# A change to a kernel

A Trainium2 kernel in raw Bass. Each change is traced through the code before it is run; then its result is given, and at the end why.

## The inputs

From the reference program:

~~~python
kernel_name = 'mk_conv_preact_d2_conv_nhwc384_r4_37ca4e'
~~~

The reference program's inputs, by name, type and shape:

~~~text
x: float32 [32, 56, 56, 96]
L0_conv_qkv_w: float32 [288, 96]
L0_conv_qkv_b: float32 [288]
L0_conv_proj_w: float32 [96, 96]
L0_conv_proj_b: float32 [96]
L0_conv_rel_table: float32 [169, 12]
~~~

## The kernel

This version passes the check below. Parts that the changes do not touch are left out, as marked.

~~~python
from contextlib import ExitStack
import numpy as np
import concourse.bass as bass
from concourse import mybir
F32 = mybir.dt.float32
BF16 = mybir.dt.bfloat16
ALU = mybir.AluOpType
ACT = mybir.ActivationFunctionType
AX = mybir.AxisListType
IMAGES, SIDE, C = 32, 56, 96
WIN, SHIFT, HEADS = 7, 3, 12
L = WIN * WIN
D = C // HEADS
UNITS = SIDE // WIN
PAIRS = SIDE // WIN // 2
STEPS = UNITS * PAIRS
TOK = UNITS * L
HQ = 4
HG = HEADS // HQ
HP = HEADS // 2
HALF = HEADS // 2 * L
SC = HEADS * L
VC = 2 * (D + 1)
GRP = 3
EPS = 1e-5
TINY = 1e-36
ROWS2 = 2 * SIDE
TILES = 4
GROUPS = SIDE // (2 * TILES)
GTOK = TILES * ROWS2
ALL_UNITS = IMAGES * UNITS
ALL_STEPS = IMAGES * STEPS
ALL_GROUPS = IMAGES * GROUPS
LOADS = UNITS
LOAD_AT, FILL_AT, STATS_AT, HIGH_AT, LOW_AT = -74, -46, -45, -24, -22
QK_AT, V_AT, O_AT, TURN_O_AT, PROJ_AT, X1_AT, X1_STATS_AT = -11, 0, 6, 7, 8, 9, 11
STAGE_AT = -6
Y_AT, WIDE_AT, DEEP_AT, RATIO_AT, OUT_AT, STORE_AT = 45, 46, 47, 48, 49, 50
NORM1 = dict(aggr=-17, mean=-16, dev=-15, var=-15, root=-14, scale=-13, bias=-13, fold=-12, fold_v=-2)
NORM2 = dict(aggr=38, mean=39, dev=40, var=40, root=41, scale=42, bias=42, fold=43)
FIRST_SLOT, END_SLOT = LOAD_AT, STEPS * (IMAGES - 1) + 4 * GROUPS + STORE_AT
K_ID, K_ROLL, K_BAND, K_GRP = 0, 128, 240, 336
K_MASK = 432
K_HALF = K_MASK + 4 * L
K_WIDE = K_HALF + 2
K_COUNT = K_WIDE + ROWS2
K_N = K_COUNT + ROWS2
def shape_constants():
    k = np.zeros((128, K_N), np.float32)
    k[:, K_ID:K_ID + 128] = np.eye(128)
    for j in range(2 * SIDE):
        k[j // SIDE * SIDE + (j % SIDE + SHIFT) % SIDE, K_ROLL + j] = 1
    for c in range(C):
        k[max(0, c - 10):min(C, c + 10), K_BAND + c] = 1
        k[c // GRP * GRP:(c // GRP + 1) * GRP, K_GRP + c] = 1.0 / GRP
    place = (np.arange(SIDE) + SHIFT) % SIDE
    near = (np.abs(place[:, None] - place[None, :]) <= 2).astype(np.float32)
    for h in range(2):
        rows = slice(SIDE * h, SIDE * h + SIDE)
        k[rows, K_WIDE + SIDE * h:K_WIDE + SIDE * h + SIDE] = near
        k[rows, K_COUNT + SIDE * h:K_COUNT + SIDE * h + SIDE] = near * near.sum(0)[None, :]
    t = np.arange(L)
    region = [t // WIN >= WIN - SHIFT, t % WIN >= WIN - SHIFT]
    for last_row in range(2):
        for last_col in range(2):
            for w in range(2):
                cut = np.zeros((L, L), bool)
                if last_row:
                    cut |= region[0][:, None] != region[0][None, :]
                if last_col and w == 1:
                    cut |= region[1][:, None] != region[1][None, :]
                at = K_MASK + (2 * last_row + last_col) * L
                k[64 * w:64 * w + L, at:at + L] = np.where(cut, -100.0, 0.0)
    for h in range(2):
        k[64 * h:64 * h + L, K_HALF + h] = 1
    return k
def units(s, at):
    k = s - at
    return [k // 4] if k % 4 == 0 and 0 <= k // 4 < ALL_UNITS else []
def images(s, at):
    k = s - at
    return [k // STEPS] if k % STEPS == 0 and 0 <= k // STEPS < IMAGES else []
def group_of(k):
    m, v = divmod(k - Y_AT // 4, UNITS)
    return GROUPS * m + v if 0 <= m < IMAGES and v < GROUPS else None
def groups(s, at):
    k = s - at
    if k % 4:
        return []
    g = group_of(k // 4 + Y_AT // 4)
    return [] if g is None else [g]
def steps(j):
    return [j] if 0 <= j < ALL_STEPS else []
def build(nc, x, wT, bias_row, pT, pb_row, flipped, consts, out):
    ctx = ExitStack()
    with ctx:
        def sb(name, shape, dt=F32):
            return ctx.enter_context(nc.sbuf_tensor(name, shape, dt))
        def psum(name, shape):
            return ctx.enter_context(nc.psum_tensor(name, shape, F32))
        def signal(name):
            return ctx.enter_context(nc.semaphore(name))
        K = sb("K", [128, K_N])
        ident = K[:, K_ID:K_ID + 128]
# ... lines 105 to 110 left out
        WT = sb("WT", [C + 1, 3 * C])
        W32 = sb("W32", [C + 1, 3 * C])
        WH = sb("WH", [C + 1, 3 * C], BF16)
        WL = sb("WL", [C + 1, 3 * C], BF16)
        PT = sb("PT", [C + 1, C])
        DG = sb("DG", [C + 1, C])
        table = [sb(f"table{i}", [128, SC]) for i in range(4)]
        tok_in = [sb(f"tok_in{i}", [2 * SIDE, 4, C]) for i in range(LOADS)]
        X = [sb(f"X{i}", [C, UNITS * TOK]) for i in range(2)]
        XH = sb("XH", [C + 1, UNITS * TOK + 16], BF16)
        XL = sb("XL", [C + 1, UNITS * TOK + 16], BF16)
        qn = [[sb(f"qn{p}{i}", [C, 2 * TOK], BF16) for i in range(2)] for p in "hl"]
        kn = [[sb(f"kn{p}{i}", [C, 2 * TOK], BF16) for i in range(2)] for p in "hl"]
        QS = [sb(f"QS{i}", [128, HG, 2 * TOK + 16], BF16) for i in range(2)]
        KS = sb("KS", [128, HG, 2 * TOK], BF16)
        KE = [sb(f"KE{i}", [128, HEADS, 2 * TOK], BF16) for i in range(2)]
        V = [sb(f"V{i}", [128, UNITS, HP, 2, D + 1]) for i in range(2)]
        T = [sb(f"T{i}", [128, HEADS, 64]) for i in range(4)]
        MX = [sb(f"MX{i}", [128, HEADS]) for i in range(4)]
        P32 = [sb(f"P32{i}", [128, HEADS, L]) for i in range(3)]
        bias_raw = P32[0][:, :, :].rearrange("p h k -> p (h k)").rearrange("p (k h) -> p k h", h=HEADS)
        rden = sb("rden", [128, PAIRS * HEADS])
        O = [sb(f"O{i}", [128, PAIRS, C]) for i in range(2)]
        OT = sb("OT", [C + 1, TOK])
        X1 = [sb(f"X1{i}", [C + 1, SIDE, SIDE]) for i in range(2)]
        Y = sb("Y", [ROWS2, TILES, C])
        SQ = sb("SQ", [ROWS2, TILES, C])
        wsq = sb("wsq", [C, GTOK])
        wy2 = sb("wy2", [C, GTOK])
        rd = sb("rd", [ROWS2, TILES * C])
        dent = sb("dent", [ROWS2, TILES * C])
        numt = sb("numt", [ROWS2, TILES * C])
        tok_out = [sb(f"tok_out{i}", [ROWS2, TILES, C]) for i in range(2)]
        stats = [sb(f"stats{i}", [C, UNITS, 6]) for i in range(2)]
        mv = [sb(f"mv{i}", [C, 2]) for i in range(2)]
        g = [sb(f"g{i}", [C, 14]) for i in range(2)]
# ... lines 147 to 151 left out
        bankA, bankB, bankC = (psum(f"pM{i}", [128, 512]) for i in range(3))
# ... lines 153 to 161 left out
        stored = [signal(f"stored{i}") for i in range(2)]
        xT_made = signal("xT_made")
        x_kept = signal("x_kept")
# ... lines 165 to 170 left out
        ql_made = signal("ql_made")
        kh_made = signal("kh_made")
        kl_made = signal("kl_made")
# ... lines 174 to 180 left out
        p_made = signal("p_made")
        pv_made = signal("pv_made")
        rden_made = signal("rden_made")
        o_made = signal("o_made")
        oT_made = signal("oT_made")
        o_kept = signal("o_kept")
        proj_made = signal("proj_made")
        x1_made = signal("x1_made")
        x1_stats = signal("x1_stats")
        norm_pe = [signal("norm1_pe"), signal("norm2_pe")]
        norm_dve = [signal("norm1_dve"), signal("norm2_dve")]
        norm_act = [signal("norm1_act"), signal("norm2_act")]
        PE_LINKS, ACT_LINKS, DVE_LINKS = 3, 2, (16, 12)
        y_made = signal("y_made")
        sq_kept = signal("sq_kept")
        y_kept = signal("y_kept")
        wsq_made = signal("wsq_made")
        wsq_kept = signal("wsq_kept")
        wy_made = signal("wy_made")
# ... lines 200 to 209 left out
        def win_order(ap):
            return ap.rearrange("c (w i j) -> c i w j", w=UNITS, i=WIN)
        def image_rows(first, h2, tiles):
            rows = [(first + h2 + 2 * t + SHIFT) % SIDE for t in range(tiles)]
            cut = [t for t in range(1, tiles) if rows[t] < rows[t - 1]]
            edges = [0] + cut + [tiles]
            return [(a, b - a, rows[a]) for a, b in zip(edges[:-1], edges[1:])]
        def unit_runs(u):
            return [(h2, run) for h2 in range(2) for run in image_rows(WIN * u, h2, 4 - h2)]
        def store_runs(v):
            return [(h2, run) for h2 in range(2) for run in image_rows(2 * TILES * v, h2, TILES)]
        def loads_before(U):
            return 16 * sum(len(unit_runs(u % UNITS)) for u in range(U % LOADS, U + 1, LOADS))
        def stores_before(G):
            return 16 + 32 * sum(len(store_runs(k % GROUPS)) for k in range(G % 2, G, 2))
        scores_operands = [KS, QS[0], QS[1], KE[0], KE[1]]
        block = ctx.enter_context(nc.Block())
        @block.sync
        def _(sp):
            def load(U):
                m, u = divmod(U, UNITS)
                if U >= LOADS:
                    sp.wait_ge(xT_made, U - LOADS + 1)
                for h2, (t, n, row) in unit_runs(u):
                    src = x[m][row:row + 2 * n - 1:2, :, :].rearrange("t w c -> w t c")
                    sp.dma_start(tok_in[U % LOADS][SIDE * h2:SIDE * h2 + SIDE, t:t + n, :], src
                                 ).then_inc(loaded[U % LOADS], 16)
            def stage(S):
                b = S % 2
                sp.wait_ge(kl_made, 2 * S + 2)
                if S:
                    sp.wait_ge(staged, 16 * (3 * HG + HQ) * S)
                for r, part in enumerate((0, 0, 1)):
                    for gq in range(HG):
                        sp.dma_start(KS[r:128:4, gq, :], kn[part][b][32 * gq:32 * gq + 32, :]
                                     ).then_inc(k_stacked, 16)
                sp.wait_ge(ql_made, 2 * S + 2)
                if S >= 2:
                    sp.wait_ge(scores_made, 2 * PAIRS * (S - 1))
                for r, part in enumerate((0, 1, 0)):
                    for gq in range(HG):
                        sp.dma_start(QS[b][r:128:4, gq, 0:2 * TOK], qn[part][b][32 * gq:32 * gq + 32, :]
                                     ).then_inc(staged, 16)
                sp.wait_ge(k_stacked, 16 * 3 * HG * (S + 1))
                for i in range(HQ):
                    rows = slice(32 * i, 32 * i + 32)
                    sp.dma_start(KE[b][rows, i::HQ, :], KS[rows, :, :]).then_inc(staged, 16)
            def store(G):
                m, v = divmod(G, GROUPS)
                sp.wait_ge(out_made, G + 1)
                for h2, (t, n, row) in store_runs(v):
                    dst = out[m][row:row + 2 * n - 1:2, :, :].rearrange("t w c -> w t c")
                    at, cut = SIDE * h2, SIDE - SHIFT
                    sp.dma_start(dst[SHIFT:, :, :], tok_out[G % 2][at:at + cut, t:t + n, :]
                                 ).then_inc(stored[G % 2], 16)
                    sp.dma_start(dst[0:SHIFT, :, :], tok_out[G % 2][at + cut:at + SIDE, t:t + n, :]
                                 ).then_inc(stored[G % 2], 16)
            sp.dma_start(K[:, :], consts).then_inc(consts_in, 16)
            for U in range(UNITS):
                load(U)
            sp.dma_start(WT[0:C, :], wT).then_inc(consts_in, 16)
            sp.dma_start(WT[C:C + 1, :], bias_row).then_inc(consts_in, 16)
            sp.dma_start(PT[0:C, :], pT).then_inc(consts_in, 16)
            sp.dma_start(PT[C:C + 1, :], pb_row).then_inc(consts_in, 16)
            for i in range(2):
                sp.dma_start(tok_out[i][0:1, 0, :], pb_row).then_inc(stored[i], 16)
            sp.wait_ge(pool_fills, 1)
            for q in range(L):
                i, j = q // WIN, q % WIN
                src = flipped[WIN - 1 - i:2 * WIN - 1 - i, WIN - 1 - j:2 * WIN - 1 - j, :]
                sp.dma_start(bias_raw[q:q + 65:64, :, :].rearrange("p (i j) h -> p i (j h)", i=WIN),
                             src.rearrange("(o i) j h -> o i (j h)", o=1).broadcast_to([2, WIN, WIN * HEADS])
                             ).then_inc(bias_in, 16)
            sp.wait_ge(dve_fills, len(scores_operands))
            for s in range(FIRST_SLOT, END_SLOT + 1):
                for U in units(s, LOAD_AT):
                    if U >= UNITS:
                        load(U)
                for U in units(s, STAGE_AT - 4):
                    if U % 2:
                        stage(U // 2)
                for G in groups(s, STORE_AT):
                    store(G)
            for i in range(2):
                sp.wait_ge(stored[i], stores_before(ALL_GROUPS + (ALL_GROUPS - i) % 2))
        @block.tensor
        def _(pe):
            def turn_x(U):
                pe.wait_ge(loaded[U % LOADS], loads_before(U))
                k = (4 * U + FILL_AT - 2) // 4
                G = group_of(k)
                if G is not None:
                    pe.wait_ge(y_kept, G + 1)
                elif k >= 0:
                    pe.wait_ge(v_kept, 2 * (k + 1))
                elif U:
                    pe.wait_ge(x_kept, U)
                for t in range(4):
                    n = 2 * SIDE if t < 3 else SIDE
                    mm = pe.transpose(bankA[0:C, 2 * SIDE * t:2 * SIDE * t + n], tok_in[U % LOADS][0:n, t, :],
                                      roll[0:n, 0:n])
                mm.then_inc(xT_made, 1)
            def project(dst, col, u, done):
                xs = slice(TOK * u, TOK * u + TOK)
                pe.matmul(dst[0:C, 0:TOK], WH[:, col:col + C], XH[:, xs], start=True, stop=False)
                pe.matmul(dst[0:C, 0:TOK], WH[:, col:col + C], XL[:, xs], start=False, stop=False)
                pe.matmul(dst[0:C, 0:TOK], WL[:, col:col + C], XH[:, xs], start=False, stop=True
                          ).then_inc(done, 1)
            def qk(U):
                m, u = divmod(U, UNITS)
                if u == 0:
                    pe.wait_ge(norm_dve[0], DVE_LINKS[0] * m + 14)
                pe.wait_ge(xl_made, U + 1)
                if U >= 5:
                    pe.wait_ge(x1_made, U - 4)
                elif U:
                    pe.wait_ge(ql_made, U)
                project(bankB, 0, u, q_made)
                G = group_of(U - 4)
                if G is not None:
                    pe.wait_ge(out_made, G + 1)
                elif U:
                    pe.wait_ge(kl_made, U)
                project(bankC, C, u, k_made)
            def values(U):
                m, u = divmod(U, UNITS)
                if u == 0:
                    pe.wait_ge(norm_dve[0], DVE_LINKS[0] * m + 16)
                pe.wait_ge(xl_made, min(U + 2, ALL_UNITS) if u < UNITS - 1 else U + 1)
                if U >= 2:
                    pe.wait_ge(o_kept, U - 1)
                else:
                    pe.wait_ge(x_kept, U + 12)
                for w in range(2):
                    for p in range(PAIRS):
                        at = TOK * u + L * (2 * p + w)
                        xh, xl = XH[:, at:at + 64], XL[:, at:at + 64]
                        col = (2 * p + w) * C // 2
                        for part, (lhs, rhs) in enumerate(((xh, WH), (xh, WL), (xl, WH))):
                            for h in range(2):
                                wv = rhs[:, 2 * C:3 * C].rearrange("c (a h d) -> c a h d", h=2, d=D)
                                mm = pe.matmul(bankA[64 * h:64 * h + 64, col:col + C // 2], lhs, wv[:, :, h, :],
                                               start=(part == 0), stop=(part == 2))
                mm.then_inc(v_made, 1)
            def scores(j):
                U, p = divmod(j, PAIRS)
                u = U % UNITS
                if j % (2 * PAIRS) == 0:
# ... lines 358 to 360 left out
                Q, E = QS[u // 2 % 2], KE[u // 2 % 2]
                for w in range(2):
                    at = TOK * (u % 2) + L * (2 * p + w)
                    for gq, h0, h1 in ((0, 0, 4), (1, 4, 6), (1, 6, 8), (2, 8, 12)):
                        bank, col = divmod(h0 * L, HALF)
                        mm = pe.matmul(pS[64 * w:64 * w + 64, bank, col:col + (h1 - h0) * L],
                                       Q[:, gq, at:at + 64], E[:, h0:h1, at:at + L], start=True, stop=True)
                mm.then_inc(scores_made, 1)
            def turn_scores(j):
                pe.wait_ge(shifted, j + 1)
                if j:
                    pe.wait_ge(p_made, j)
                for h in range(HP):
                    c, at = divmod(h, HP // 2)
                    mm = pe.transpose(pP[:, c, 128 * at:128 * at + 128], T[j % 4][:, 2 * h:2 * h + 2, :], ident)
                mm.then_inc(turned, 1)
            def times_v(j):
                U, p = divmod(j, PAIRS)
                pe.wait_ge(p_made, j + 1)
                if p == 0:
                    pe.wait_ge(v_kept, 2 * U + 2)
                    if U:
                        pe.wait_ge(o_made, U)
                for h in range(HP):
                    col = VC * (HP * p + h)
                    for w in range(2):
                        mm = pe.matmul(pO[64 * w:64 * w + L, col:col + VC], P32[j % 3][:, 2 * h + w, :],
                                       V[U % 2][:, 2 * p + w, h, :, :], start=True, stop=True)
                mm.then_inc(pv_made, 1)
            def turn_o(U):
                pe.wait_ge(o_made, U + 1)
                if U + 13 < ALL_UNITS:
                    pe.wait_ge(x_kept, U + 14)
                elif group_of(U + 1) is not None:
                    pe.wait_ge(y_kept, group_of(U + 1) + 1)
                elif U + 1 < ALL_UNITS:
                    pe.wait_ge(v_kept, 2 * (U + 2))
                for p in range(PAIRS):
                    mm = pe.transpose(bankA[0:C, 128 * p:128 * p + 128], O[U % 2][:, p, :], ident)
                mm.then_inc(oT_made, 1)
            def project_o(U):
                pe.wait_ge(o_kept, U + 1)
                G = group_of(U + 1)
                if G is not None:
                    pe.wait_ge(dent_made, G + 1)
                elif U + 4 < ALL_UNITS:
                    pe.wait_ge(ql_made, U + 5)
                pe.matmul(bankB[0:C, 0:TOK], PT[:, :], OT[:, :], start=True, stop=True).then_inc(proj_made, 1)
            def norm_mean(m, which):
                pe.wait_ge(norm_dve[which], DVE_LINKS[which] * m + 1)
                wait_for_statistics_bank(m, which, "mean")
                pe.matmul(bankA[0:C, 0:1], group, mv[which][:, 0:1], start=True, stop=True
                          ).then_inc(norm_pe[which], 1)
            def norm_variance(m, which):
                pe.wait_ge(norm_dve[which], DVE_LINKS[which] * m + 4)
                wait_for_statistics_bank(m, which, "var")
                pe.matmul(bankA[0:C, 0:1], group, g[which][:, V2:V2 + 1], start=True, stop=True
                          ).then_inc(norm_pe[which], 1)
            def norm_bias(m, which):
                pe.wait_ge(norm_dve[which], DVE_LINKS[which] * m + 10)
                wait_for_statistics_bank(m, which, "bias")
                if which:
                    pe.matmul(bankA[C:C + 1, 0:C], g[1][:, NB:NB + 1], ident[0:C, 0:C], start=True, stop=True
                              ).then_inc(norm_pe[1], 1)
                else:
                    pe.matmul(bankA[C:C + 1, 0:3 * C], g[0][:, NB:NB + 1], WT[0:C, :], start=True, stop=True
                              ).then_inc(norm_pe[0], 1)
            def wait_for_statistics_bank(m, which, link):
                s = STEPS * m + (NORM1, NORM2)[which][link]
                for U in units(s, V_AT):
                    pe.wait_ge(v_kept, 2 * U + 2)
                for G in groups(s, Y_AT):
                    pe.wait_ge(y_kept, G + 1)
                for U in units(s, FILL_AT):
                    pe.wait_ge(x_kept, U + 1)
                for U in units(s, TURN_O_AT):
                    pe.wait_ge(o_kept, U + 1)
            def wait_for_statistics(s):
                for which, at, reads in ((0, NORM1, (2, 5, 12)), (1, NORM2, (2, 5, 11))):
                    for link, read in zip(("mean", "var", "bias"), reads):
                        for m in images(s - 1, at[link]):
                            pe.wait_ge(norm_dve[which], DVE_LINKS[which] * m + read)
            def normalise(G):
                m, v = divmod(G, GROUPS)
                if v == 0:
                    pe.wait_ge(norm_dve[1], DVE_LINKS[1] * m + 12)
                k = (STEPS * m + 4 * v + Y_AT) // 4
                if k < ALL_UNITS:
                    pe.wait_ge(v_kept, 2 * (k + 1))
                elif k - 2 < ALL_UNITS:
                    pe.wait_ge(o_kept, k - 1)
                else:
                    pe.wait_ge(y_kept, G)
                for t in range(TILES):
                    row = 2 * (TILES * v + t)
                    mm = pe.matmul(bankA[0:ROWS2, C * t:C * t + C], X1[m % 2][:, row:row + 2, :], DG[:, :],
                                   start=True, stop=True)
                mm.then_inc(y_made, 1)
            def wide_squares(G):
                k = STEPS * (G // GROUPS) // 4 + G % GROUPS + Y_AT // 4
                pe.wait_ge(sq_kept, G + 1)
                if k + 3 < ALL_UNITS:
                    pe.wait_ge(ql_made, k + 4)
                elif k - 2 < ALL_UNITS:
                    pe.wait_ge(x1_made, k - 1)
                else:
                    pe.wait_ge(dent_made, G)
                for t in range(TILES):
                    mm = pe.matmul(bankB[0:C, ROWS2 * t:ROWS2 * t + ROWS2], SQ[:, t, :], wide_count,
                                   start=True, stop=True)
                mm.then_inc(wsq_made, 1)
            def wide_y(G):
                k = STEPS * (G // GROUPS) // 4 + G % GROUPS + Y_AT // 4
                pe.wait_ge(y_kept, G + 1)
                if k + 3 < ALL_UNITS:
                    pe.wait_ge(kl_made, k + 4)
                else:
                    pe.wait_ge(out_made, G)
                for t in range(TILES):
                    mm = pe.matmul(bankC[0:C, ROWS2 * t:ROWS2 * t + ROWS2], Y[:, t, :], wide,
                                   start=True, stop=True)
                mm.then_inc(wy_made, 1)
            def deep_squares(G):
                pe.wait_ge(wsq_kept, G + 1)
                for t in range(TILES):
                    mm = pe.matmul(bankB[0:ROWS2, C * t:C * t + C], wsq[:, ROWS2 * t:ROWS2 * t + ROWS2], band,
                                   start=True, stop=True)
                mm.then_inc(den_made, 1)
            def deep_y(G):
                pe.wait_ge(wy2_kept, G + 1)
                for t in range(TILES):
                    mm = pe.matmul(bankC[0:ROWS2, C * t:C * t + C], wy2[:, ROWS2 * t:ROWS2 * t + ROWS2], band,
                                   start=True, stop=True)
                mm.then_inc(num_made, 1)
            def turn_x1(G):
                m, v = divmod(G, GROUPS)
                pe.wait_ge(numt_made, G + 1)
                for t in range(TILES):
                    row = 2 * (TILES * v + t)
                    mm = pe.matmul(bankC[0:ROWS2, C * t:C * t + C], X1[m % 2][0:C, row:row + 2, :],
                                   ident[0:C, 0:C], start=True, stop=True)
                mm.then_inc(x1T_made, 1)
            pe.wait_ge(consts_in, 16 * 5)
            pe.wait_ge(dve_fills, len(scores_operands) + 1)
            for s in range(FIRST_SLOT, END_SLOT + 1):
                for j in steps(s + 1):
                    scores(j)
                for j in steps(s - 3):
                    times_v(j)
                wait_for_statistics(s)
                for U in units(s, V_AT):
                    values(U)
                for G in groups(s, Y_AT):
                    normalise(G)
                for U in units(s, FILL_AT):
                    turn_x(U)
                for U in units(s, TURN_O_AT):
# ... lines 518 to 540 left out
        def _(act):
            act.preload_act_table_set("natural_log_exp_and_others")
            def keep_x(U):
                m, u = divmod(U, UNITS)
                act.wait_ge(xT_made, U + 1)
                if U >= 2 * UNITS:
                    act.wait_ge(x1_made, U - 2 * UNITS + 1)
                src = bankA[0:C, 0:TOK].rearrange("c (i w j) -> c i w j", i=WIN, w=UNITS)
                act.activation(win_order(X[m % 2][:, TOK * u:TOK * u + TOK]), src, ACT.Copy).then_inc(x_kept, 1)
            def high_qk(U):
                b, s = U // 2 % 2, slice(TOK * (U % 2), TOK * (U % 2) + TOK)
                act.wait_ge(q_made, U + 1)
                if U >= 4:
                    act.wait_ge(staged, 16 * (3 * HG + HQ) * (U // 2 - 1))
                act.activation(qn[0][b][:, s], bankB[0:C, 0:TOK], ACT.Copy).then_inc(qh_made, 1)
                act.wait_ge(k_made, U + 1)
                act.activation(kn[0][b][:, s], bankC[0:C, 0:TOK], ACT.Copy).then_inc(kh_made, 1)
            def keep_v(U):
                act.wait_ge(v_made, U + 1)
                if U >= 2:
                    act.wait_ge(pv_made, PAIRS * (U - 1))
                for h in range(2):
                    ps = slice(64 * h, 64 * h + L)
                    act.activation(V[U % 2][ps, :, :, h, 0:D],
                                   bankA[ps, 0:PAIRS * C].rearrange("p (w a d) -> p w a d", w=UNITS, d=D), ACT.Copy
                                   ).then_inc(v_kept, 1)
            def exponentials(j):
                act.wait_ge(turned, j + 1)
                if j >= 3:
                    act.wait_ge(pv_made, j - 2)
                src = pP[:, :, 0:6 * 64].rearrange("p c (a q) -> p c a q", q=64)[:, :, :, 0:L]
                act.activation(P32[j % 3][:, :, :].rearrange("p (c a) q -> p c a q", c=2), src, ACT.Exp
                               ).then_inc(p_made, 1)
            def keep_o(U):
                act.wait_ge(oT_made, U + 1)
                if U:
                    act.wait_ge(proj_made, U)
                src = bankA[0:C, :].rearrange("c (a q) -> c a q", q=64)[:, :, 0:L]
                act.activation(OT[0:C, :].rearrange("c (a q) -> c a q", q=L), src, ACT.Copy
                               ).then_inc(o_kept, 1)
            def norm_root(m, which):
                gw = g[which]
                act.wait_ge(norm_dve[which], DVE_LINKS[which] * m + 5)
                act.activation(gw[:, LN:LN + 1], gw[:, VE:VE + 1], ACT.Ln).then_inc(norm_act[which], 1)
                act.wait_ge(norm_act[which], ACT_LINKS * m + 1)
                act.activation(gw[:, R0:R0 + 1], gw[:, LN:LN + 1], ACT.Exp, scale=-0.5).then_inc(norm_act[which], 1)
            def keep_y(G):
                src = bankA[0:ROWS2, 0:TILES * C].rearrange("p (t c) -> p t c", c=C)
                act.wait_ge(y_made, G + 1)
                if G:
                    act.wait_ge(wsq_made, G)
                act.activation(SQ[:, :, :], src, ACT.Square).then_inc(sq_kept, 1)
                if G:
                    act.wait_ge(wy_made, G)
                act.activation(Y[:, :, :], src, ACT.Copy).then_inc(y_kept, 1)
            def keep_wide(G):
                act.wait_ge(wsq_made, G + 1)
                if G:
                    act.wait_ge(den_made, G)
                act.activation(wsq[:, :], bankB[0:C, 0:GTOK], ACT.Copy).then_inc(wsq_kept, 1)
                act.wait_ge(wy_made, G + 1)
                if G:
                    act.wait_ge(num_made, G)
                act.activation(wy2[:, :], bankC[0:C, 0:GTOK], ACT.Square).then_inc(wy2_kept, 1)
            def invert(G):
                act.wait_ge(den_made, G + 1)
                if G:
                    act.wait_ge(numt_made, G)
                act.activation(rd[:, :], bankB[0:ROWS2, 0:TILES * C], ACT.Ln, bias=tiny[0:ROWS2, 0:1]
                               ).then_inc(ln_made, 1)
                act.wait_ge(ln_made, G + 1)
                act.activation(rd[:, :], rd[:, :], ACT.Exp, scale=-1.0).then_inc(rd_made, 1)
            act.wait_ge(ones_ended, 1)
            act.wait_ge(dve_setup, 1)
# ... lines 615 to 636 left out
        def _(dve):
            def add_bias(j):
                U, p = divmod(j, PAIRS)
                dve.wait_ge(scores_made, j + 1)
                if j >= 4:
                    dve.wait_ge(turned, j - 3)
                tab = table[2 * (U % UNITS == UNITS - 1) + (p == PAIRS - 1)]
                dve.tensor_tensor(T[j % 4][:, :, 0:L].rearrange("p (b h) k -> p b h k", b=2),
                                  pS[:, :, 0:HALF].rearrange("p b (h k) -> p b h k", k=L),
                                  tab[:, :].rearrange("p (b h k) -> p b h k", b=2, k=L), ALU.add
                                  ).then_inc(biased, 1)
            def maximum(j):
                dve.wait_ge(biased, j + 1)
                dve.tensor_reduce(MX[j % 4][:, :], T[j % 4][:, :, 0:L],
                                  AX.X, ALU.max).then_inc(maxed, 1)
            def low_q(U):
                b, s = U // 2 % 2, slice(TOK * (U % 2), TOK * (U % 2) + TOK)
                dve.wait_ge(qh_made, U + 1)
                dve.tensor_tensor(qn[1][b][:, s], bankB[0:C, 0:TOK], qn[0][b][:, s], ALU.subtract
                                  ).then_inc(ql_made, 1)
            def low_k(U):
                b, s = U // 2 % 2, slice(TOK * (U % 2), TOK * (U % 2) + TOK)
                dve.wait_ge(kh_made, U + 1)
                dve.tensor_tensor(kn[1][b][:, s], bankC[0:C, 0:TOK], kn[0][b][:, s], ALU.subtract
                                  ).then_inc(kl_made, 1)
            got = pO[:, 0:PAIRS * HP * VC].rearrange("p (a d) -> p a d", d=D + 1)
            def invert_sums(U):
                dve.wait_ge(pv_made, PAIRS * U + PAIRS)
                if U:
                    dve.wait_ge(o_made, U)
                dve.reciprocal(rden[:, :], got[:, :, D]).then_inc(rden_made, 1)
            def divide_o(U):
                dve.wait_ge(rden_made, U + 1)
                if U >= 2:
                    dve.wait_ge(oT_made, U - 1)
                dve.tensor_tensor(O[U % 2][:, :, :].rearrange("p a (h d) -> p (a h) d", d=D), got[:, :, 0:D],
                                  rden[:, :].unsqueeze(2).broadcast_to([128, PAIRS * HEADS, D]), ALU.mult
                                  ).then_inc(o_made, 1)
            def add_residual(U):
                m, u = divmod(U, UNITS)
                dve.wait_ge(proj_made, U + 1)
                if m >= 2:
                    dve.wait_ge(x1T_made, GROUPS * (m - 2) + min(u, GROUPS - 1) + 1)
                dst = X1[m % 2][0:C, WIN * u:WIN * u + WIN, :].rearrange("c i (w j) -> c i w j", j=WIN)
                src = bankB[0:C, 0:TOK].rearrange("c (w i j) -> c i w j", w=UNITS, i=WIN)
                dve.tensor_tensor(dst, src, win_order(X[m % 2][:, TOK * u:TOK * u + TOK]), ALU.add
                                  ).then_inc(x1_made, 1)
            def stats_of_x1(U):
                m, u = divmod(U, UNITS)
                dve.wait_ge(x1_made, U + 1)
                dve.bn_stats(stats[1][:, u, :],
                             X1[m % 2][0:C, WIN * u:WIN * u + WIN, :].rearrange("c i w -> c (i w)")
                             ).then_inc(x1_stats, 1)
            def stats_of_x(U):
                m, u = divmod(U, UNITS)
                dve.wait_ge(x_kept, U + 1)
                dve.bn_stats(stats[0][:, u, :], X[m % 2][:, TOK * u:TOK * u + TOK]).then_inc(x_stats, 1)
            def norm_link(m, which, k, ins):
                ins.then_inc(norm_dve[which], 1)
                dve.wait_ge(norm_dve[which], DVE_LINKS[which] * m + k)
            def norm_mean(m, which):
                dve.wait_ge((x_stats, x1_stats)[which], UNITS * (m + 1))
                norm_link(m, which, 1, dve.bn_aggr(mv[which][:, :], stats[which][:, :, :].rearrange("c u s -> c (u s)")))
            def norm_deviation(m, which):
                gw, mw = g[which], mv[which]
                dve.wait_ge(norm_pe[which], PE_LINKS * m + 1)
                norm_link(m, which, 2, dve.tensor_copy(gw[:, MEAN:MEAN + 1], bankA[0:C, 0:1]))
                norm_link(m, which, 3, dve.tensor_tensor(gw[:, DEV:DEV + 1], mw[:, 0:1], gw[:, MEAN:MEAN + 1],
                                                         ALU.subtract))
                norm_link(m, which, 4, dve.scalar_tensor_tensor(
                    out=gw[:, V2:V2 + 1], in0=gw[:, DEV:DEV + 1], scalar=gw[:, DEV:DEV + 1], in1=mw[:, 1:2],
                    op0=ALU.mult, op1=ALU.add))
            def norm_variance(m, which):
                dve.wait_ge(norm_pe[which], PE_LINKS * m + 2)
                norm_link(m, which, 5, dve.tensor_scalar(g[which][:, VE:VE + 1], bankA[0:C, 0:1], EPS,
                                                         None, ALU.add))
            def norm_scale(m, which):
                gw = g[which]
                def col(i):
                    return gw[:, i:i + 1]
# ... lines 717 to 725 left out
            def fold_qk(m):
                qk = slice(0, 2 * C)
                dve.wait_ge(norm_pe[0], PE_LINKS * m + 3)
                norm_link(m, 0, 12, dve.tensor_tensor(W32[C:C + 1, :], bankA[C:C + 1, 0:3 * C], WT[C:C + 1, :],
                                                      ALU.add))
                if m:
                    dve.wait_ge(k_made, UNITS * m)
                norm_link(m, 0, 13, dve.tensor_copy(WH[:, qk], W32[:, qk]))
                norm_link(m, 0, 14, dve.tensor_tensor(WL[:, qk], W32[:, qk], WH[:, qk], ALU.subtract))
            def fold_v(m):
                of_v = slice(2 * C, 3 * C)
                if m:
                    dve.wait_ge(v_made, UNITS * m)
                norm_link(m, 0, 15, dve.tensor_copy(WH[:, of_v], W32[:, of_v]))
                norm_link(m, 0, 16, dve.tensor_tensor(WL[:, of_v], W32[:, of_v], WH[:, of_v], ALU.subtract))
            def fold_norm2(m):
                dve.wait_ge(norm_pe[1], PE_LINKS * m + 3)
                if m:
                    dve.wait_ge(y_made, GROUPS * m)
                norm_link(m, 1, 11, dve.tensor_copy(DG[C:C + 1, :], bankA[C:C + 1, 0:C]))
                norm_link(m, 1, 12, dve.tensor_scalar(DG[0:C, :], ident[0:C, 0:C], g[1][:, RS:RS + 1], None, ALU.mult))
            def scale_squares(G):
                dve.wait_ge(rd_made, G + 1)
                if G:
                    dve.wait_ge(ratio_made, G)
                dve.scalar_tensor_tensor(out=dent[:, :], in0=bankB[0:ROWS2, 0:TILES * C], scalar=TINY,
                                         in1=rd[:, :], op0=ALU.add, op1=ALU.mult).then_inc(dent_made, 1)
            def scale_boxes(G):
                dve.wait_ge(num_made, G + 1)
                if G:
                    dve.wait_ge(out_made, G)
                dve.scalar_tensor_tensor(out=numt[:, :], in0=bankC[0:ROWS2, 0:TILES * C], scalar=TINY,
                                         in1=rd[:, :], op0=ALU.add, op1=ALU.mult).then_inc(numt_made, 1)
            def ratio(G):
                dve.wait_ge(dent_made, G + 1)
                dve.wait_ge(numt_made, G + 1)
                dve.scalar_tensor_tensor(out=numt[:, :], in0=dent[:, :], scalar=-2.0, in1=numt[:, :],
                                         op0=ALU.add, op1=ALU.mult).then_inc(ratio_made, 1)
            def result(G):
                dve.wait_ge(x1T_made, G + 1)
                dve.wait_ge(ratio_made, G + 1)
                dve.wait_ge(stored[G % 2], stores_before(G))
                dve.tensor_tensor(tok_out[G % 2][:, :, :].rearrange("p t c -> p (t c)"),
                                  bankC[0:ROWS2, 0:TILES * C], numt[:, :], ALU.subtract).then_inc(out_made, 1)
            def setup_link(k, ins):
                ins.then_inc(dve_setup, 1)
                dve.wait_ge(dve_setup, k)
            def make_tables():
                dve.wait_ge(bias_in, 16 * L)
                setup_link(5, dve.tensor_copy(table[0][:, :].rearrange("p (h k) -> p h k", h=HEADS),
                                              bias_raw[:, :, :].rearrange("p k h -> p h k")))
                for i, t in enumerate((3, 2, 1, 0)):
                    mask = K[:, K_MASK + L * t:K_MASK + L * t + L].unsqueeze(1).broadcast_to([128, HEADS, L])
                    setup_link(6 + i, dve.tensor_tensor(
                        table[t][:, :].rearrange("p (h k) -> p h k", h=HEADS),
                        table[0][:, :].rearrange("p (h k) -> p h k", h=HEADS), mask, ALU.add))
            for t in scores_operands:
                dve.memset(t[tuple([slice(None)] * len(t.shape))], 0.0).then_inc(dve_fills, 1)
            dve.memset(pO[:, :], 1.0).then_inc(dve_fills, 1)
            dve.wait_ge(consts_in, 16 * 5)
# ... lines 786 to 846 left out
        def _(pool):
            def high_x(U):
                m, u = divmod(U, UNITS)
                s = slice(TOK * u, TOK * u + TOK)
                pool.wait_ge(x_kept, U + 1)
                if m:
                    pool.wait_ge(v_made, U - UNITS + 1)
                pool.tensor_copy(XH[0:C, s], X[m % 2][:, s]).then_inc(xh_made, 1)
            def low_x(U):
                m, u = divmod(U, UNITS)
                s = slice(TOK * u, TOK * u + TOK)
                pool.wait_ge(xh_made, U + 1)
                pool.tensor_tensor(XL[0:C, s], X[m % 2][:, s], XH[0:C, s], ALU.subtract).then_inc(xl_made, 1)
            def shift(j):
                pool.wait_ge(maxed, j + 1)
                t = T[j % 4][:, :, 0:L]
                pool.tensor_tensor(t, t, MX[j % 4][:, :].unsqueeze(2).broadcast_to([128, HEADS, L]),
                                   ALU.subtract).then_inc(shifted, 1)
            zero = [P32[0], XL, V[0], V[1], T[0], T[1], T[2], T[3], O[0], O[1]]
            one = [XH, OT, X1[0], X1[1]]
            for t in zero:
                pool.memset(t[tuple([slice(None)] * len(t.shape))], 0.0).then_inc(pool_fills, 1)
            for t in one:
                pool.memset(t[tuple([slice(None)] * len(t.shape))], 1.0).then_inc(pool_fills, 1)
            pool.wait_ge(pool_fills, len(zero) + len(one))
            pool.memset(XH[0:C, UNITS * TOK:], 0.0).then_inc(ones_ended, 1)
            for s in range(FIRST_SLOT, END_SLOT + 1):
                for j in steps(s + 1):
                    shift(j)
                for U in units(s, HIGH_AT):
                    high_x(U)
                for U in units(s, LOW_AT):
                    low_x(U)
def kernel(x, L0_conv_qkv_w, L0_conv_qkv_b, L0_conv_proj_w, L0_conv_proj_b, L0_conv_rel_table):
    import concourse.bacc as bacc
    from concourse.bass_utils import run_bass_kernel_spmd
    side = 2 * WIN - 1
    arrays = {
        "x": np.ascontiguousarray(x),
        "wT": np.ascontiguousarray(np.asarray(L0_conv_qkv_w).T),
        "bias_row": np.ascontiguousarray(np.asarray(L0_conv_qkv_b).reshape(1, 3 * C)),
        "pT": np.ascontiguousarray(np.asarray(L0_conv_proj_w).T),
        "pb_row": np.ascontiguousarray(np.asarray(L0_conv_proj_b).reshape(1, C)),
        "flipped": np.ascontiguousarray(np.asarray(L0_conv_rel_table).reshape(side, side, HEADS)[::-1, ::-1]),
        "consts": shape_constants(),
    }
    nc = bacc.Bacc("TRN2", target_bir_lowering=False, num_devices=1)
    args = [nc.dram_tensor(k, a.shape, mybir.dt.from_np(a.dtype), kind="ExternalInput").ap()
            for k, a in arrays.items()]
    out = nc.dram_tensor("out", (IMAGES, SIDE, SIDE, C), F32, kind="ExternalOutput").ap()
    build(nc, *args, out)
    r = run_bass_kernel_spmd(nc, [arrays], core_ids=[0])
    return r.results[0]["out"]
~~~

## The check

Each version is built for the chip and then run in the instruction-level simulator with its race detector on. The run must end, and the outputs must be finite and agree with the reference within bounds. A version can fail by a data race, a semaphore race, a deadlock, NaN or inf, wrong values, a read of memory that it has not written, or a refusal by the build. The simulator fills memory that was never written with NaN and refuses most reads of bytes that still belong to an earlier tile. The race detector takes semaphore waits and drains, with what follows from them, as order. Queue order serves between TensorE's matmuls and transposes, except in the row-tile case below; on another engine it does not order a compute instruction's write after an earlier compute instruction's read, whatever the distance. It also counts as data races, when nothing orders them, two engines on one PSUM bank and 32-partition quadrant, reads included; two matmuls from different row tiles of one tiling mode into one bank and quadrant; and two Pool instructions in which different Q7 cores both read or both write the same 16 partitions, the cores being counted from each operand's start partition. A wait on an engine's compute instruction covers its earlier compute instructions. Most reads of SBUF or PSUM bytes last written under another tensor's name are refused, padding included.

## Change 1, to the kernel above

~~~diff
--- before.py
+++ after.py
@@ -32,11 +32,12 @@
 ALL_STEPS = IMAGES * STEPS
 ALL_GROUPS = IMAGES * GROUPS
 LOADS = UNITS
-LOAD_AT, FILL_AT, STATS_AT, HIGH_AT, LOW_AT = -74, -46, -45, -24, -22
-QK_AT, V_AT, O_AT, TURN_O_AT, PROJ_AT, X1_AT, X1_STATS_AT = -11, 0, 6, 7, 8, 9, 11
-STAGE_AT = -6
+LOAD_AT, FILL_AT, STATS_AT, HIGH_AT, LOW_AT = -78, -50, -49, -28, -26
+QK_AT, V_AT, O_AT, TURN_O_AT, PROJ_AT, X1_AT, X1_STATS_AT = -15, 0, 6, 7, 8, 9, 11
+STAGE_AT = -10
+QK_AHEAD, X_AHEAD = (1 - QK_AT) // 4, (2 - FILL_AT) // 4
 Y_AT, WIDE_AT, DEEP_AT, RATIO_AT, OUT_AT, STORE_AT = 45, 46, 47, 48, 49, 50
-NORM1 = dict(aggr=-17, mean=-16, dev=-15, var=-15, root=-14, scale=-13, bias=-13, fold=-12, fold_v=-2)
+NORM1 = dict(aggr=-21, mean=-20, dev=-19, var=-19, root=-18, scale=-17, bias=-17, fold=-16, fold_v=-2)
 NORM2 = dict(aggr=38, mean=39, dev=40, var=40, root=41, scale=42, bias=42, fold=43)
 FIRST_SLOT, END_SLOT = LOAD_AT, STEPS * (IMAGES - 1) + 4 * GROUPS + STORE_AT
 K_ID, K_ROLL, K_BAND, K_GRP = 0, 128, 240, 336
@@ -53,7 +54,7 @@
     for c in range(C):
         k[max(0, c - 10):min(C, c + 10), K_BAND + c] = 1
         k[c // GRP * GRP:(c // GRP + 1) * GRP, K_GRP + c] = 1.0 / GRP
-    place = (np.arange(SIDE) + SHIFT) % SIDE
+    place = np.arange(SIDE)
     near = (np.abs(place[:, None] - place[None, :]) <= 2).astype(np.float32)
     for h in range(2):
         rows = slice(SIDE * h, SIDE * h + SIDE)
@@ -132,7 +133,7 @@
         rden = sb("rden", [128, PAIRS * HEADS])
         O = [sb(f"O{i}", [128, PAIRS, C]) for i in range(2)]
         OT = sb("OT", [C + 1, TOK])
-        X1 = [sb(f"X1{i}", [C + 1, SIDE, SIDE]) for i in range(2)]
+        X1 = [sb(f"X1{i}", [C + 1, SIDE * SIDE + 8]) for i in range(2)]
         Y = sb("Y", [ROWS2, TILES, C])
         SQ = sb("SQ", [ROWS2, TILES, C])
         wsq = sb("wsq", [C, GTOK])
@@ -187,6 +188,7 @@
         proj_made = signal("proj_made")
         x1_made = signal("x1_made")
         x1_stats = signal("x1_stats")
+        wrapped = signal("wrapped")
         norm_pe = [signal("norm1_pe"), signal("norm2_pe")]
         norm_dve = [signal("norm1_dve"), signal("norm2_dve")]
         norm_act = [signal("norm1_act"), signal("norm2_act")]
@@ -221,7 +223,7 @@
         def loads_before(U):
             return 16 * sum(len(unit_runs(u % UNITS)) for u in range(U % LOADS, U + 1, LOADS))
         def stores_before(G):
-            return 16 + 32 * sum(len(store_runs(k % GROUPS)) for k in range(G % 2, G, 2))
+            return 16 + 16 * sum(len(store_runs(k % GROUPS)) for k in range(G % 2, G, 2))
         scores_operands = [KS, QS[0], QS[1], KE[0], KE[1]]
         block = ctx.enter_context(nc.Block())
         @block.sync
@@ -259,10 +261,7 @@
                 sp.wait_ge(out_made, G + 1)
                 for h2, (t, n, row) in store_runs(v):
                     dst = out[m][row:row + 2 * n - 1:2, :, :].rearrange("t w c -> w t c")
-                    at, cut = SIDE * h2, SIDE - SHIFT
-                    sp.dma_start(dst[SHIFT:, :, :], tok_out[G % 2][at:at + cut, t:t + n, :]
-                                 ).then_inc(stored[G % 2], 16)
-                    sp.dma_start(dst[0:SHIFT, :, :], tok_out[G % 2][at + cut:at + SIDE, t:t + n, :]
+                    sp.dma_start(dst, tok_out[G % 2][SIDE * h2:SIDE * h2 + SIDE, t:t + n, :]
                                  ).then_inc(stored[G % 2], 16)
             sp.dma_start(K[:, :], consts).then_inc(consts_in, 16)
             for U in range(UNITS):
@@ -296,7 +295,7 @@
         def _(pe):
             def turn_x(U):
                 pe.wait_ge(loaded[U % LOADS], loads_before(U))
-                k = (4 * U + FILL_AT - 2) // 4
+                k = U - X_AHEAD
                 G = group_of(k)
                 if G is not None:
                     pe.wait_ge(y_kept, G + 1)
@@ -320,12 +319,12 @@
                 if u == 0:
                     pe.wait_ge(norm_dve[0], DVE_LINKS[0] * m + 14)
                 pe.wait_ge(xl_made, U + 1)
-                if U >= 5:
-                    pe.wait_ge(x1_made, U - 4)
+                if U >= QK_AHEAD + 2:
+                    pe.wait_ge(x1_made, U - QK_AHEAD - 1)
                 elif U:
                     pe.wait_ge(ql_made, U)
                 project(bankB, 0, u, q_made)
-                G = group_of(U - 4)
+                G = group_of(U - QK_AHEAD - 1)
                 if G is not None:
                     pe.wait_ge(out_made, G + 1)
                 elif U:
@@ -339,7 +338,7 @@
                 if U >= 2:
                     pe.wait_ge(o_kept, U - 1)
                 else:
-                    pe.wait_ge(x_kept, U + 12)
+                    pe.wait_ge(x_kept, U + X_AHEAD)
                 for w in range(2):
                     for p in range(PAIRS):
                         at = TOK * u + L * (2 * p + w)
@@ -389,8 +388,8 @@
                 mm.then_inc(pv_made, 1)
             def turn_o(U):
                 pe.wait_ge(o_made, U + 1)
-                if U + 13 < ALL_UNITS:
-                    pe.wait_ge(x_kept, U + 14)
+                if U + 1 + X_AHEAD < ALL_UNITS:
+                    pe.wait_ge(x_kept, U + 2 + X_AHEAD)
                 elif group_of(U + 1) is not None:
                     pe.wait_ge(y_kept, group_of(U + 1) + 1)
                 elif U + 1 < ALL_UNITS:
@@ -403,8 +402,8 @@
                 G = group_of(U + 1)
                 if G is not None:
                     pe.wait_ge(dent_made, G + 1)
-                elif U + 4 < ALL_UNITS:
-                    pe.wait_ge(ql_made, U + 5)
+                elif U + 1 + QK_AHEAD < ALL_UNITS:
+                    pe.wait_ge(ql_made, U + 2 + QK_AHEAD)
                 pe.matmul(bankB[0:C, 0:TOK], PT[:, :], OT[:, :], start=True, stop=True).then_inc(proj_made, 1)
             def norm_mean(m, which):
                 pe.wait_ge(norm_dve[which], DVE_LINKS[which] * m + 1)
@@ -444,6 +443,7 @@
                 m, v = divmod(G, GROUPS)
                 if v == 0:
                     pe.wait_ge(norm_dve[1], DVE_LINKS[1] * m + 12)
+                    pe.wait_ge(wrapped, (UNITS + 1) * (m + 1))
                 k = (STEPS * m + 4 * v + Y_AT) // 4
                 if k < ALL_UNITS:
                     pe.wait_ge(v_kept, 2 * (k + 1))
@@ -452,15 +452,15 @@
                 else:
                     pe.wait_ge(y_kept, G)
                 for t in range(TILES):
-                    row = 2 * (TILES * v + t)
-                    mm = pe.matmul(bankA[0:ROWS2, C * t:C * t + C], X1[m % 2][:, row:row + 2, :], DG[:, :],
+                    at = ROWS2 * (TILES * v + t)
+                    mm = pe.matmul(bankA[0:ROWS2, C * t:C * t + C], X1[m % 2][:, at:at + ROWS2], DG[:, :],
                                    start=True, stop=True)
                 mm.then_inc(y_made, 1)
             def wide_squares(G):
                 k = STEPS * (G // GROUPS) // 4 + G % GROUPS + Y_AT // 4
                 pe.wait_ge(sq_kept, G + 1)
-                if k + 3 < ALL_UNITS:
-                    pe.wait_ge(ql_made, k + 4)
+                if k + QK_AHEAD < ALL_UNITS:
+                    pe.wait_ge(ql_made, k + QK_AHEAD + 1)
                 elif k - 2 < ALL_UNITS:
                     pe.wait_ge(x1_made, k - 1)
                 else:
@@ -472,8 +472,8 @@
             def wide_y(G):
                 k = STEPS * (G // GROUPS) // 4 + G % GROUPS + Y_AT // 4
                 pe.wait_ge(y_kept, G + 1)
-                if k + 3 < ALL_UNITS:
-                    pe.wait_ge(kl_made, k + 4)
+                if k + QK_AHEAD < ALL_UNITS:
+                    pe.wait_ge(kl_made, k + QK_AHEAD + 1)
                 else:
                     pe.wait_ge(out_made, G)
                 for t in range(TILES):
@@ -496,9 +496,9 @@
                 m, v = divmod(G, GROUPS)
                 pe.wait_ge(numt_made, G + 1)
                 for t in range(TILES):
-                    row = 2 * (TILES * v + t)
-                    mm = pe.matmul(bankC[0:ROWS2, C * t:C * t + C], X1[m % 2][0:C, row:row + 2, :],
-                                   ident[0:C, 0:C], start=True, stop=True)
+                    at = ROWS2 * (TILES * v + t)
+                    mm = pe.transpose(bankC[0:ROWS2, C * t:C * t + C], X1[m % 2][0:C, at:at + ROWS2],
+                                      ident[0:C, 0:C])
                 mm.then_inc(x1T_made, 1)
             pe.wait_ge(consts_in, 16 * 5)
             pe.wait_ge(dve_fills, len(scores_operands) + 1)
@@ -677,15 +677,14 @@
                 dve.wait_ge(proj_made, U + 1)
                 if m >= 2:
                     dve.wait_ge(x1T_made, GROUPS * (m - 2) + min(u, GROUPS - 1) + 1)
-                dst = X1[m % 2][0:C, WIN * u:WIN * u + WIN, :].rearrange("c i (w j) -> c i w j", j=WIN)
+                dst = X1[m % 2][0:C, TOK * u + SHIFT:TOK * u + SHIFT + TOK].rearrange("c (i w j) -> c i w j", i=WIN, j=WIN)
                 src = bankB[0:C, 0:TOK].rearrange("c (w i j) -> c i w j", w=UNITS, i=WIN)
                 dve.tensor_tensor(dst, src, win_order(X[m % 2][:, TOK * u:TOK * u + TOK]), ALU.add
                                   ).then_inc(x1_made, 1)
             def stats_of_x1(U):
                 m, u = divmod(U, UNITS)
                 dve.wait_ge(x1_made, U + 1)
-                dve.bn_stats(stats[1][:, u, :],
-                             X1[m % 2][0:C, WIN * u:WIN * u + WIN, :].rearrange("c i w -> c (i w)")
+                dve.bn_stats(stats[1][:, u, :], X1[m % 2][0:C, TOK * u + SHIFT:TOK * u + SHIFT + TOK]
                              ).then_inc(x1_stats, 1)
             def stats_of_x(U):
                 m, u = divmod(U, UNITS)
@@ -857,6 +856,18 @@
                 s = slice(TOK * u, TOK * u + TOK)
                 pool.wait_ge(xh_made, U + 1)
                 pool.tensor_tensor(XL[0:C, s], X[m % 2][:, s], XH[0:C, s], ALU.subtract).then_inc(xl_made, 1)
+            def wrap(U):
+                m, u = divmod(U, UNITS)
+                of_row = X1[m % 2][0:C, 0:SIDE * SIDE].rearrange("c (r w) -> c r w", w=SIDE)
+                after = X1[m % 2][0:C, SIDE:SIDE + SIDE * SIDE - SIDE].rearrange("c (r w) -> c r w", w=SIDE)
+                pool.wait_ge(x1_stats, U + 1)
+                n = WIN if u < UNITS - 1 else WIN - 1
+                pool.tensor_copy(of_row[:, WIN * u:WIN * u + n, 0:SHIFT], after[:, WIN * u:WIN * u + n, 0:SHIFT]
+                                 ).then_inc(wrapped, 1)
+                if n < WIN:
+                    end = SIDE * SIDE
+                    pool.tensor_copy(X1[m % 2][0:C, end - SIDE:end - SIDE + SHIFT], X1[m % 2][0:C, end:end + SHIFT]
+                                     ).then_inc(wrapped, 1)
             def shift(j):
                 pool.wait_ge(maxed, j + 1)
                 t = T[j % 4][:, :, 0:L]
@@ -877,6 +888,12 @@
                     high_x(U)
                 for U in units(s, LOW_AT):
                     low_x(U)
+                for U in units(s, X1_STATS_AT + 1):
+                    if U % UNITS < UNITS - 1:
+                        wrap(U)
+                for U in units(s, X1_AT + 1):
+                    if U % UNITS == UNITS - 1:
+                        wrap(U)
 def kernel(x, L0_conv_qkv_w, L0_conv_qkv_b, L0_conv_proj_w, L0_conv_proj_b, L0_conv_rel_table):
     import concourse.bacc as bacc
     from concourse.bass_utils import run_bass_kernel_spmd
~~~

### Trace

1. Hunks in order.
- Constants: LOAD, FILL, STATS, HIGH, LOW, QK, STAGE and NORM1 (except fold_v) move 4 slots earlier. QK_AHEAD = 16//4 = 4, X_AHEAD = 52//4 = 13.
- `place = np.arange(SIDE)`: K_WIDE and K_COUNT in unrolled column order.
- X1 becomes flat, [97, 3144].
- New semaphore `wrapped`.
- `stores_before` counts 16 per run; `store` issues one DMA per run.
- turn_x, qk, values, turn_o, project_o, wide_squares, wide_y: bank A/B/C waits rewritten with X_AHEAD and QK_AHEAD.
- normalise: waits `wrapped >= 9(m+1)`, reads X1 flat at 112(4v+t).
- turn_x1: matmul becomes transpose into bankC.
- add_residual and stats_of_x1: X1 columns 392u+3 .. 392u+395.
- Pool: `wrap(U)`, at slot 4U+12 for u<7 and slot 4U+10 for u=7.

2. Renamed offsets. With the old constants the formulas give QK_AHEAD = 12//4 = 3 and X_AHEAD = 48//4 = 12. These reproduce the old numbers: `U >= 5`, `U - 4`, `U + 12`, `U + 14`, `U + 5`, `k + 4`. The old k = (4U-48)//4 = U-12 matches too. New values: turn_x(U) sits at 4U-50, and values(U-13) at 4U-52, so k = U-13 names the previous bankA user. qk(U) sits at 4U-15; project_o(U-6) is at 4U-16, and `x1_made >= U-5` is its reader. The shift is a whole unit, so the slot pattern modulo 4 is kept.

3. Does the new wait on `wrapped` close a cycle? For m=0, normalise(0) is at slot 45 and waits `wrapped >= 9`. Wraps for U=0..6 give 1 each, and wrap(7) gives 2, total 9. wrap(7) is issued on Pool at slot 28+10 = 38 and begins `pool.wait_ge(x1_stats, 8)`. stats_of_x1(7) carries X1_AT = 9, so slot 37 on DVE. Pool therefore waits at slot 38 on a DVE instruction of slot 37.

4. What does Pool hold back meanwhile? In slot 38 `shift(39)` is issued before the wrap; shift(40) comes in slot 39, after it. Offsets for the score chain: PE does scores(j) at j-1 and times_v(j) at j+3; Pool does shift(j) at j-1, waiting `maxed >= j+1`. The PE line for turn_scores and the DVE slot loop are left out. What DVE does around stats_of_x1(7): `add_bias(j)` waits `scores_made >= j+1` and `turned >= j-3`. With j near 40, `turned >= 37` needs shift(36), long issued. invert_sums at O_AT: unit 8 at slot 38 needs `pv_made >= 36`, times_v(35), slot 38.

5. Can PE, blocked on shift(40), hold back DVE before slot 37 ends? turn_scores(40) waits `shifted >= 41`. The head of the PE loop holds scores (s+1) and times_v (s-3); times_v(j) needs p_made j+1, so turn_scores(j) lies between slot j-1 and j+3. Pool's shift(j) at j-1 follows scores(j) at j-1 through DVE add_bias and maximum, so add_bias(40) and maximum(40) sit around slot 39. PE items of slot 39 after scores(40): Whether turn_scores(40) precedes anything DVE needs ahead of stats_of_x1(7) depends on the unprinted loops. A turn in the same slot as its scores would stall PE for the whole chain; the four T buffers suggest a lag, but that is unseen. The printed lines show no cycle.

6. Correction on order within Pool: wrap(6) is at 24+12 = 36, wrap(7) at 38, so they are in order. For U=8, slot 44. `wrapped` has a single incrementing engine and is waited on only at full image totals.

7. Neighbours of the copies in wrap(7). First copy: n=6, writes columns 56r..56r+3 for r=49..54, reads 56(r+1)..+3, that is rows 50..55. Second copy: writes 3080..3083 (row 55), reads 3136..3139. So the first reads row 55's head and the second writes it, on Pool, with no wait between them. The check says queue order off TensorE does not order a compute instruction's write after an earlier compute instruction's read, whatever the distance. This is a write after read on the same bytes: partitions 0..95, columns 3080..3083 of X1[0].

8. Does any line close it? The only wait in wrap is `pool.wait_ge(x1_stats, U + 1)`, before both copies. The first copy does `.then_inc(wrapped, 1)`, but Pool never waits on `wrapped`. No drain is printed. The pair is unordered on every schedule, first at U=7.

9. Is there an earlier one, across calls? wrap(0) writes heads of rows 0..6 and reads heads of rows 1..7 (row 7's head, 392..395, is written by add_residual(0), whose range ends at 395). wrap(1) writes heads of rows 7..13, so it writes 392..395, which wrap(0) read. Order could come through `x1_stats >= 2` or through another wait of Pool. wrap(0) is at slot 12; shift(14) follows at slot 13 and increments `shifted`, and a wait on an engine's compute instruction covers its earlier compute instructions. The chain shifted>=15, turn_scores(14), then DVE add_bias(18) waiting `turned >= 15` lands near slot 17. stats_of_x1(1) is at slot 15. Pool's own shift(17) in slot 16 waits maxed>=18, behind add_bias(17), which waits `turned >= 14`, shift(13), issued in slot 12 before wrap(0). That misses by one. A path through PE program order, turn_scores(14) before scores(17), could close it; that line is left out. So this one is possible, and of the same kind.

10. In-place overlap inside one copy: source is 56 elements above destination, row r+1's head read and also written in the same instruction. An ascending walk reads each head before overwriting it. The Trainium skill, VectorE: DVE Perf Modes, warns of such overlap for the 2-port modes of DVE; for Pool the Trainium skill does not say. It is left open and comes second.

11. First writes and bounds. X1 is memset to 1.0 whole by Pool under its own name, so columns 0..3 and row 96 are written. Last add_residual ends at 3139 ≤ 3144. `after` spans 56..3136, 55 rows; r ≤ 54 fits. normalise reads up to 112·28 = 3136.

12. Other X1 order. wrap against add_residual(U+1): its range starts at 392(u+1)+3, disjoint from the heads wrap(U) touches up to 392(u+1)+3. stats_of_x1(U) reads are covered by the `x1_stats` wait. turn_x1 follows normalise on PE, which waited on `wrapped`.

13. Operands and stores. The transpose takes [96,112] fp32 with ident[0:96,0:96] into bankC[0:112, 96 columns], the same form as turn_x. One DMA per run adds 16, matching `16 * sum(len(store_runs))`. Flat column 56r+c holds rolled column c-3, original column c, consistent with unrolled `place` and the direct store.

14. Earlier staging. stage(S) writes QS[S%2] and KE[S%2] at slot 8S+4-14 = 8S-10, guarded by `scores_made >= 8(S-1)`, scores(8S-9), on PE at slot 8S-10. It waits `kl_made >= 2S+2`, low_k(2S+1), behind qk(2S+1) at 8S-11. Neither depends on SP's later work; the guard is met.

15. Weighing. The write after read in step 7 is certain once wrap(7) runs: the second `pool.tensor_copy` overwrites 3080..3083 with nothing ordering it behind the first. The cross-call pair of step 9 may be reported sooner and is the same class. A hang at slot 38 is only possible and rests on unseen lines. The forecast is a data race on X1.

Verdict before the run: it fails with a data race (chance of passing: 9 in 100).

### Result

The version failed with a data race.

~~~text
RaceCondition: Single-core race (core 0)
WRITE(X10) without proper synchronization with prior op READ(X10) which is Pool instruction #98, but this WRITE is only synchronized with Pool instructions through #97.
Prior Instruction I-88983 :  PL TensorCopy wait:S[x1_stats]>=7 out=[dt.float32@X10_set+2352:[[3144, 96], [56, 7], [1, 3]]] in=[dt.float32@X10_set+2408:[[3144, 96], [56, 7], [1, 3]]]  update:S[wrapped]++1
Current Instruction I-88991 :  PL TensorCopy wait:S[x1_stats]>=8 out=[dt.float32@X10_set+2744:[[3144, 96], [56, 6], [1, 3]]] in=[dt.float32@X10_set+2800:[[3144, 96], [56, 6], [1, 3]]]  update:S[wrapped]++1
~~~

## Trying a fix

Step 9's cross-call pair, here wrap(6) and wrap(7): the read at 2408 of stride 56, count 7 ends at 2744, where the `x1_stats>=8` write starts. Step 7's pair remains too. Each copy must wait for all earlier copies, through `wrapped`: nine per image plus `u`.

~~~diff
--- before.py
+++ after.py
@@ -862,4 +862,6 @@
                 after = X1[m % 2][0:C, SIDE:SIDE + SIDE * SIDE - SIDE].rearrange("c (r w) -> c r w", w=SIDE)
                 pool.wait_ge(x1_stats, U + 1)
+                if U:
+                    pool.wait_ge(wrapped, (UNITS + 1) * m + u)
                 n = WIN if u < UNITS - 1 else WIN - 1
                 pool.tensor_copy(of_row[:, WIN * u:WIN * u + n, 0:SHIFT], after[:, WIN * u:WIN * u + n, 0:SHIFT]
@@ -867,4 +869,5 @@
                 if n < WIN:
                     end = SIDE * SIDE
+                    pool.wait_ge(wrapped, (UNITS + 1) * m + UNITS)
                     pool.tensor_copy(X1[m % 2][0:C, end - SIDE:end - SIDE + SHIFT], X1[m % 2][0:C, end:end + SHIFT]
                                      ).then_inc(wrapped, 1)
~~~

Before wrap(U) exactly 9m+u increments exist, and before the second copy of an image's last wrap 9m+8, so both waits are reachable and cover every earlier copy. They also order each later increment behind those that the TensorE wait counts. Pool waits only on its own earlier work, so no new cycle arises. The remaining risk is a fault hidden behind this one, in later images or in the transpose of X1. Chance of passing: 85 in 100.

The patched version passed the check.

The run confirms that both ordering faults in `wrap` are gone for the checker, and the outputs hold; the patched version was not run on a chip. The patch cures the fault with real waits and keeps the whole change. It gives up any overlap between consecutive copies of `wrap` on Pool. The `+ UNITS` wait was not tested alone. Earlier wraps raised no report before the patch, so their waits may add no order.

## Why change 1 failed

The rule is the check's: off TensorE, queue order does not order a compute instruction's write after an earlier compute instruction's read, at any distance. Before the change Pool made no copy inside `X1`, so no such pair existed there. In the failing version the reported calls stand two slots apart, 36 and 38. Earlier wraps stand four slots apart and were likely ordered through `shifted`, `scores_made` and `maxed`, in loops left out.

Likely only the checker objects. The Trainium skill, GPSIMD Engine Reference, says a core starts the next instruction after finishing its share of the previous one, and all operands here start at partition 0, so on each partition the same core makes both accesses. Not run on a chip.

The trace in hindsight. The outcome was reached mainly through a neighbouring pair. Steps 7, 8 and 15 rested on the two copies inside wrap(7), a second fault that the patched version closes with its `+ UNITS` wait. Step 9 had the mechanism of the reported pair but traced only wrap(0) against wrap(1), which was not reported; step 6 called slots 36 and 38 "in order", which is issue order alone and not an order that the check accepts for this pair, and did not test the two-slot gap. Steps 4, 5 and 9 rested on left-out loops. The patched version keeps wrap(7) at slot 38 and the overlap inside one copy, so the doubts of steps 5 and 10 close, for the simulator only.

To carry over. When an instruction on an engine other than TensorE overwrites bytes that an earlier one on the same engine read, within one call or across calls, look for a semaphore wait or drain that orders the pair, directly or through other engines, beginning with the pairs that the schedule places closest together.
